# A change to a kernel

A Trainium2 kernel in Tile. Each change is traced through the code before it is run; then its result is given, and at the end why.

## The inputs

From the reference program:

~~~python
kernel_name = 'mk_adj_resnorm_d2_adj_128_ddecc1'
def setup_inputs(seed: int = 0):
    np.random.seed(seed)
    _w = jnp.asarray
    def _rec_inputs():
        import jax
        import jax.numpy as jnp
        _gk = jax.random.key(seed)
        x = -0.0005207 + 1.001 * jax.random.normal(jax.random.fold_in(_gk, 1), (3327, 128), jnp.float32)
        _a = jax.random.bernoulli(jax.random.fold_in(_gk, 2), 0.00120228, (3327, 3327))
        _a = jnp.logical_or(_a, jnp.eye(3327, dtype=bool))
        _af = _a.astype(jnp.float32)
        _af = _af * jax.random.uniform(jax.random.fold_in(_gk, 3), (3327, 3327), jnp.float32, 0.05, 1)
        adj = _af
        return x, adj
    x, adj = _rec_inputs()
    def _L0_gnn_setup():
        import jax, jax.numpy as jnp
        import numpy as np
        N = 16384
        IN_DIM = 128
        OUT_DIM = 128
        def _message(X, A, W):
            deg = jnp.sum(A, axis=1, keepdims=True)
            A_norm = A / jnp.where(deg > 0, deg, 1.0)
            return A_norm @ X @ W
        key = jax.random.key(seed)
        k1, k2, k3, k4 = jax.random.split(key, 4)
        X = jax.random.normal(k1, (N, IN_DIM), dtype=jnp.float32)
        A = jax.random.uniform(k2, (N, N), dtype=jnp.float32)
        W_in = jax.random.normal(k3, (IN_DIM, OUT_DIM), dtype=jnp.float32) / np.sqrt(IN_DIM)
        W_out = jax.random.normal(k4, (IN_DIM, OUT_DIM), dtype=jnp.float32) / np.sqrt(IN_DIM)
        return {'X': X, 'A': A, 'W_in': W_in, 'W_out': W_out}
    _L0_gnn_all = _L0_gnn_setup()
    _L0_gnn_in = {k: v for k, v in _L0_gnn_all.items() if k in ('W_in', 'W_out', )}
    del _L0_gnn_all
    def _L1_gnn_setup():
        import jax, jax.numpy as jnp
        import numpy as np
        N = 1024
        D = 128
        H = 8
        key = jax.random.key(seed)
        ks = jax.random.split(key, 7)
        s = (D * H) ** (-0.5)
        return {'x': jax.random.normal(ks[0], (N, D), dtype=jnp.float32), 'spatial_encoding': jax.random.normal(ks[1], (N, N), dtype=jnp.float32), 'edge_encoding': jax.random.normal(ks[2], (N, N), dtype=jnp.float32), 'Wq': jax.random.normal(ks[3], (D * H, D), dtype=jnp.float32) * s, 'Wk': jax.random.normal(ks[4], (D * H, D), dtype=jnp.float32) * s, 'Wv': jax.random.normal(ks[5], (D * H, D), dtype=jnp.float32) * s, 'Wo': jax.random.normal(ks[6], (D, D * H), dtype=jnp.float32) * s}
    _L1_gnn_all = _L1_gnn_setup()
    _L1_gnn_in = {k: v for k, v in _L1_gnn_all.items() if k in ('Wq', 'Wk', 'Wv', 'Wo', )}
    del _L1_gnn_all
    return {
        "x": x,
        "adj": adj,
        "L0_gnn_W_in": _L0_gnn_in["W_in"],
        "L0_gnn_W_out": _L0_gnn_in["W_out"],
        "L1_gnn_Wq": _L1_gnn_in["Wq"],
        "L1_gnn_Wk": _L1_gnn_in["Wk"],
        "L1_gnn_Wv": _L1_gnn_in["Wv"],
        "L1_gnn_Wo": _L1_gnn_in["Wo"],
    }
~~~

## The kernel

This version passes the check below. Parts that the changes do not touch are left out, as marked.

~~~python
from contextlib import ExitStack
import concourse.bass as bass
import concourse.tile as tile
from concourse import mybir
from concourse._compat import with_exitstack
from concourse.bass import ds
from concourse.masks import make_identity
F32 = mybir.dt.float32
BF16 = mybir.dt.bfloat16
U32 = mybir.dt.uint32
I32 = mybir.dt.int32
AF = mybir.ActivationFunctionType
ALU = mybir.AluOpType
AX = mybir.AxisListType
ENG = mybir.EngineType
PSUM = bass.MemoryType.PSUM
DRAM = bass.MemoryType.DRAM
P = 128
N = 3327
NT = 26
NP = NT * P
D = 128
H = 8
HEADS = D
G = NP * D
NB = 512
BLOCKS = [(n0, min(NB, N - n0)) for n0 in range(0, N, NB)]
GH = 4
NG = HEADS // GH
PARTS = 3
QROWS = [0, 0, 0, 1, 1, 2]
KROWS = [(0, 3), (3, 2), (5, 1)]
KR = 8 * len(QROWS)
VW = H + 1
CW = 10
SLOTS = 16
EPS = 1e-5
LOWEST = -3.0e38
MW = 1024
THIRD = N // 3
QUARTER = 32
STRIPE = 26
PACE = 4
LEAD = 38
TURN = 8
MIXED = (0, 2)
PAIRED = MW
SLOTS_MX = 5
def paired_from(head):
    return -head * N % (2 * D)
def bank_cuts(width):
    return [(c, min(NB, width - c)) for c in range(0, width, NB)]
@with_exitstack
def gnn_layers(ctx: ExitStack, tc: tile.TileContext, x, adj, adjt, w_in, w_out, wq, wk, wv, wo, out):
    nc = tc.nc
    const = ctx.enter_context(tc.tile_pool(name="const", bufs=1))
    dram = ctx.enter_context(tc.tile_pool(name="dram", bufs=1, space=DRAM))
    ident = const.tile([P, P], F32, name="ident")
    make_identity(nc, ident)
    eps = const.tile([P, 1], F32, name="eps")
    nc.vector.memset(eps, EPS)
    x1 = const.tile([P, NT, D], F32, name="x1")
    near = const.tile([P, NT, SLOTS], U32, name="near")
    weight = const.tile([P, NT, SLOTS], F32, name="weight")
    gain = const.tile([P, NT, SLOTS], F32, name="gain")
    bad = const.tile([1, 1], I32, name="bad")
    q_d = dram.tile([PARTS * H, G + N], BF16, name="q_d")
    k_d = dram.tile([PARTS * H, G], BF16, name="k_d")
    kk_d = dram.tile([2 * PARTS * H, G // 2], BF16, name="kk_d")
    v_d = dram.tile([G, VW], F32, name="v_d")
    qf_d = dram.tile([G, H], F32, name="qf_d")
    kf_d = dram.tile([G, H], F32, name="kf_d")
    kn_d = dram.tile([N, HEADS * H], F32, name="kn_d")
    vn_d = dram.tile([N, HEADS * H], F32, name="vn_d")
    ones_d = dram.tile([2, NP], BF16, name="ones_d")
    negmax_d = dram.tile([NG * len(BLOCKS), 2, GH * NB], BF16, name="negmax_d")
    flatmax_d = dram.tile([2, G], BF16, name="flatmax_d")
    o_d = dram.tile([H + 1, G], F32, name="o_d")
    near_d = dram.tile([G, CW], F32, name="near_d")
    def norm_stats(rows, stats, small):
        st = small.tile([P, nc.vector.BN_STATS_DIM], F32, name="st")
        nc.vector.bn_stats(st, rows)
        nc.vector.bn_aggr(stats, st)
    def apply_norm(rows, stats, small, dst):
        nt = rows.shape[1]
        std = small.tile([P, nt], F32, name="std")
        nc.scalar.activation(std, stats[:, :, 1], AF.Sqrt, bias=eps)
        rstd = small.tile([P, nt], F32, name="rstd")
        nc.vector.reciprocal(rstd, std)
        for t in range(nt):
            nc.vector.tensor_scalar(
                dst(t), rows[:, t, :], stats[:, t, 0:1], rstd[:, t : t + 1], op0=ALU.subtract, op1=ALU.mult
            )
    c_att = ExitStack()
    with ExitStack() as c0:
        keep = c0.enter_context(tc.tile_pool(name="keep", bufs=1, side="right"))
        x1t = keep.tile([P, NP], F32, name="x1t")
        ws = {name: keep.tile([P, H * D], F32, name=name) for name in ("wq", "wk", "wv")}
        with ExitStack() as c1:
            first = c1.enter_context(tc.tile_pool(name="first", bufs=1))
            x0 = first.tile([P, NT, D], F32, name="x0")
            nc.sync.dma_start(x0, x.rearrange("(t p) d -> p t d", p=P))
            for name in ("w_in", "w_out"):
                ws[name] = first.tile([P, D], F32, name=name)
            for name, w in (("w_in", w_in), ("w_out", w_out), ("wq", wq), ("wk", wk), ("wv", wv)):
                nc.gpsimd.dma_start(ws[name], w)
            ones = first.tile([2, NP], BF16, name="ones")
# ... lines 108 to 110 left out
            zeros = first.tile([1, G - HEADS * N, CW], F32, name="zeros")
# ... lines 112 to 117 left out
            big = c1.enter_context(tc.tile_pool(name="big", bufs=1))
            rows = c1.enter_context(tc.tile_pool(name="rows", bufs=6))
            small = c1.enter_context(tc.tile_pool(name="small", bufs=2))
            unread = big.tile([P, N], BF16, name="unread")
            count = big.tile([P, NT], F32, name="count")
            below = big.tile([P, NT], F32, name="below")
            top_w = big.tile([P, NT, 3 * 8], F32, name="top_w")
            top_at = big.tile([P, NT, 3 * 8], U32, name="top_at")
            slot = big.tile([P, NT, SLOTS], U32, name="slot")
            recip, yt = {}, {}
            degs = {}
            for name in ("in", "out"):
                degs[name] = big.tile([P, NT], F32, name=f"deg_{name}")
                recip[name] = big.tile([P, NT], F32, name=f"recip_{name}")
            pos = big.tile([P, NT], F32, name="pos")
            def inverse(name, ts):
                deg, r = degs[name][:, ts], recip[name][:, ts]
                nc.vector.scalar_tensor_tensor(pos[:, ts], deg, 0.0, deg, op0=ALU.is_gt, op1=ALU.mult)
                nc.vector.scalar_tensor_tensor(r, deg, 0.0, pos[:, ts], op0=ALU.is_le, op1=ALU.add)
                nc.vector.reciprocal(r, r)
            def mixed(name, t, ps):
                mix = ps.tile([P, D], F32, name="mix")
                nc.tensor.matmul(mix, yt[name][:, t * P : (t + 1) * P], ws[f"w_{name}"], start=True, stop=True)
                nc.vector.scalar_tensor_tensor(
                    x0[:, t, :], mix, recip[name][:, t : t + 1], x0[:, t, :], op0=ALU.mult, op1=ALU.add
                )
            with tc.tile_pool(name="ps_acc", bufs=1, space=PSUM) as ps_acc:
                for name, a, other in (("out", adj, "in"), ("in", adjt, "out")):
                    acc = ps_acc.tile([P, len(BLOCKS), NB], F32, name="acc")
                    deg = degs[other]
                    for t in range(NT):
                        a_t = rows.tile([P, N], F32, name="a_t")
                        (nc.sync, nc.scalar)[t % 2].dma_start(a_t, a[t * P : (t + 1) * P, :])
                        nc.scalar.activation(unread, a_t, AF.Copy, accum_out=deg[:, t : t + 1])
                        for b, (n0, w) in enumerate(BLOCKS):
                            nc.tensor.matmul(acc[:, b, :w], x0[:, t, :], a_t[:, n0 : n0 + w], start=t == 0, stop=t == NT - 1)
                        if name == "in":
                            nc.vector.tensor_reduce(below[:, t : t + 1], a_t, axis=AX.X, op=ALU.min)
                            inverse("out", slice(t, t + 1))
                            mixed("out", t, ps_acc)
                            continue
                        nc.scalar.activation(unread, a_t, AF.Sign, accum_out=count[:, t : t + 1])
                        for c in range(3):
                            part = a_t[:, c * THIRD : (c + 1) * THIRD]
                            nc.vector.max(top_w[:, t, 8 * c : 8 * c + 8], part)
                            nc.vector.max_index(top_at[:, t, 8 * c : 8 * c + 8], top_w[:, t, 8 * c : 8 * c + 8], part)
                        nc.vector.max(weight[:, t, :8], top_w[:, t, :])
                        nc.vector.max_index(slot[:, t, :8], weight[:, t, :8], top_w[:, t, :])
                        rest = small.tile([P, 3 * 8], F32, name="rest")
                        nc.vector.match_replace(rest, weight[:, t, :8], top_w[:, t, :], 0.0)
                        nc.vector.max(weight[:, t, 8:], rest)
                        nc.vector.max_index(slot[:, t, 8:], weight[:, t, 8:], rest)
                    yt[name] = big.tile([P, NP], F32, name=f"yt_{name}")
# ... lines 171 to 175 left out
            where = big.tile([P, NT, SLOTS], F32, name="where")
            slot_f = big.tile([P, NT, SLOTS], F32, name="slot_f")
            nc.vector.tensor_copy(slot_f, slot)
            at_f = big.tile([P, NT, 3 * 8], F32, name="at_f")
            nc.vector.tensor_copy(at_f, top_at)
            for c in range(1, 3):
                nc.vector.tensor_scalar(at_f[:, :, 8 * c : 8 * c + 8], at_f[:, :, 8 * c : 8 * c + 8], float(c * THIRD), None, op0=ALU.add)
            place = big.tile([P, 3 * 8], F32, name="place")
            for c in range(3 * 8):
                nc.gpsimd.memset(place[:, c : c + 1], float(c))
            for t0 in range(0, NT, 2):
                these = slice(t0, t0 + 2)
                shape = [P, 2, SLOTS, 3 * 8]
                hit = small.tile(shape, F32, name="hit")
# ... lines 190 to 195 left out
                nc.vector.tensor_mul(hit, hit, at_f[:, these, None, :].to_broadcast(shape))
                nc.vector.tensor_reduce(where[:, these, :], hit, axis=AX.X, op=ALU.add)
            nc.vector.tensor_scalar(where, where, float(N - 1), None, op0=ALU.min)
            nc.vector.tensor_copy(near, where)
            with tc.tile_pool(name="ps_mix", bufs=2, space=PSUM) as ps_mix:
                stats = big.tile([P, NT, 2], F32, name="stats")
# ... lines 202 to 205 left out
                for t0 in range(0, NT, 4):
                    tr = ps_mix.tile([P, 4, P], F32, name="tr")
# ... lines 208 to 211 left out
                over = small.tile([P, NT], F32, name="over")
                used = small.tile([P, NT, SLOTS], F32, name="used")
                nc.vector.tensor_scalar(used, weight, 0.0, None, op0=ALU.is_gt)
                nc.vector.tensor_reduce(over, used, axis=AX.X, op=ALU.add)
                nc.vector.tensor_tensor(over, over, count, op=ALU.not_equal)
                nc.vector.tensor_scalar(below, below, -1.0, 0.0, op0=ALU.mult, op1=ALU.max)
                nc.vector.tensor_add(over, over, below)
                nc.vector.tensor_tensor(used[:, :, 1:], where[:, :, 1:], where[:, :, : SLOTS - 1], op=ALU.is_equal)
                nc.vector.tensor_mul(used[:, :, 1:], used[:, :, 1:], weight[:, :, 1:])
                twice = small.tile([P, NT], F32, name="twice")
                nc.vector.tensor_reduce(twice, used[:, :, 1:], axis=AX.X, op=ALU.max)
                nc.vector.tensor_add(over, over, twice)
                most = small.tile([P, 1], F32, name="most")
                nc.vector.reduce_max(most, over, axis=AX.X)
                mark = small.tile([P, 1], F32, name="mark")
                nc.vector.tensor_scalar(mark, most, 0.0, None, op0=ALU.is_gt)
                ones = small.tile([P, 1], F32, name="ones")
                nc.vector.memset(ones, 1.0)
                marks = ps_mix.tile([1, 1], F32, name="marks", bufs=1)
                nc.tensor.matmul(marks, mark, ones, start=True, stop=True)
                nc.vector.tensor_copy(bad, marks)
        early = c_att.enter_context(tc.tile_pool(name="early", bufs=1))
        load = c_att.enter_context(tc.tile_pool(name="load", bufs=2))
        q_pool = []
        coming = {}
        def load_group(g):
            k = k_st[g % 2]
            v4 = load.tile([P, GH, NT, VW], F32, name="v4")
            heads = k_d[:, g * GH * N : g * GH * N + GH * N]
            pairs = []
            for slot, parts in KROWS:
                src = heads[: H * parts].rearrange("r (j n) -> r j n", j=GH)
                pairs.append((k[H * slot : H * slot + H * parts, :, :N], src))
                rows = slice(64 + H * slot, 64 + H * slot + H * parts)
                for j in range(GH):
                    if j not in MIXED:
                        pairs.append((k[rows, j, :N], src[:, j]))
                        continue
                    n0 = paired_from(g * GH + j)
                    at = ((g * GH + j) * N + n0) // 2
                    for s in range(2):
                        pairs.append(
                            (
                                k[rows, j, s * PAIRED // 2 : (s + 1) * PAIRED // 2],
                                kk_d.rearrange("(a d h) x -> d a h x", a=PARTS, d=2)[s, :parts, :, at : at + PAIRED // 2],
                            )
                        )
                    if n0:
                        pairs.append((k[rows, j, PAIRED : PAIRED + n0], src[:, j, :n0]))
                    pairs.append((k[rows, j, PAIRED + n0 : N], src[:, j, PAIRED + n0 :]))
            for j in range(GH):
                at = (g * GH + j) * N
                pairs.append((v4[:, j, :, :], v_d[at : at + NP, :].rearrange("(t p) w -> p t w", p=P)))
            coming[g] = pairs
            return k, v4
        def load_queries(g, b):
            n0, w = BLOCKS[b]
            wp = -(-w // P) * P
            q = q_pool[0].tile([P, GH, NB], BF16, name="q_st")
            at = g * GH * N + n0
            pairs = coming[g, b] = []
            for base in (0, 64):
                for slot, part in enumerate(QROWS):
                    r = base + H * slot
                    src = q_d[part * H : (part + 1) * H, at : at + GH * N].rearrange("h (j n) -> h j n", j=GH)
                    pairs.append((q[r : r + H, :, :wp], src[:, :, :wp]))
            return q
        groups, queries = {}, {}
        def group_of(g):
            if g not in groups:
                groups[g] = load_group(g)
            return groups[g]
        def queries_of(g, b):
            if (g, b) not in queries:
                queries[g, b] = load_queries(g, b)
            return queries[g, b]
        def begin(what):
            nc.sync.dma_start(*coming[what].pop(0))
            if not coming[what]:
                del coming[what]
        def begin_all(what):
            while what in coming:
                begin(what)
        def begin_next():
            if coming:
                begin(min(coming, key=lambda what: not isinstance(what, tuple)))
        k_st = [early.tile([P, GH, NP], BF16, name="k_st0")]
        for j in range(GH):
            nc.sync.dma_start(k_st[0][KR : KR + 2, j, :], ones_d)
        with ExitStack() as c1:
            stage = c1.enter_context(tc.tile_pool(name="stage", bufs=2, side="right"))
            vbuf = c1.enter_context(tc.tile_pool(name="vbuf", bufs=1, side="right"))
            ps_pr = c1.enter_context(tc.tile_pool(name="ps_pr", bufs=4, space=PSUM))
            v_sb = [vbuf.tile([P, D, VW], F32, name=f"v_sb{i}") for i in range(2)]
            for v in v_sb:
                nc.gpsimd.memset(v, 1.0)
            def mixed_keys(s, full, sb):
                pairs = full.rearrange("p h (c a) -> p h c a", a=2)
                both = stage.tile([P, 2, H, D // 2], F32, name="both")
                nc.gpsimd.tensor_add(both[:, 0], pairs[:, :, :, 0], pairs[:, :, :, 1])
                nc.gpsimd.tensor_sub(both[:, 1], pairs[:, :, :, 0], pairs[:, :, :, 1])
                left = stage.tile([P, 2, H, D // 2], F32, name="left", bufs=3)
                nc.scalar.mul(sb[:, 0, :, :, s], both, 0.5)
                nc.vector.scalar_tensor_tensor(left, both, 0.5, sb[:, 0, :, :, s], op0=ALU.mult, op1=ALU.subtract)
                nc.scalar.copy(sb[:, 1, :, :, s], left)
                nc.vector.tensor_sub(sb[:, 2, :, :, s], left, sb[:, 1, :, :, s])
            def store_mixed(t, sb):
                for head in range(HEADS):
                    if head % GH not in MIXED:
                        continue
                    first = (head * N + paired_from(head)) // (2 * D)
                    p0, p1 = max(first, t * P), min(first + PAIRED // (2 * D), (t + 1) * P)
                    while p0 < p1:
                        n = 1 << (p1 - p0).bit_length() - 1
                        nc.sync.dma_start(
                            kk_d[:, p0 * D : (p0 + n) * D].rearrange("r (p c) -> p r c", p=n),
                            sb[p0 - t * P : p0 - t * P + n].rearrange("p a d h s c -> p (a d h) (s c)"),
                        )
                        p0 += n
            for t in range(NT // 2):
                g = slice(2 * t * P * D, 2 * (t + 1) * P * D)
                parts_of = {}
                for name in ("wq", "wk"):
                    parts_of[name] = stage.tile([P, PARTS, H, 2, D], BF16, name="parts", bufs=3)
                both_sb = stage.tile([P, PARTS, 2, H, 2, D // 2], BF16, name="both_sb")
                for s in range(2):
                    for name in ("wq", "wk", "wv"):
                        pr = ps_pr.tile([P, H * D], F32, name="pr")
                        rows = x1t[:, 2 * t * P : 2 * (t + 1) * P].rearrange("d (p s) -> d s p", s=2)[:, s]
                        for c, w in bank_cuts(H * D):
                            nc.tensor.matmul(pr[:, c : c + w], rows, ws[name][:, c : c + w], start=True, stop=True)
                        if name == "wv":
                            v = v_sb[s]
# ... lines 345 to 347 left out
                        full = stage.tile([P, H, D], F32, name="full", bufs=4)
                        nc.scalar.mul(full.rearrange("p h c -> p (h c)"), pr, 0.5 * D**-0.5 if name == "wq" else 1.0)
                        flat = stage.tile([P, D, H], F32, name="flat", bufs=3)
                        if name == "wq":
                            nc.gpsimd.tensor_copy(flat, full.rearrange("p h c -> p c h"))
                        else:
                            nc.scalar.copy(flat, pr.rearrange("p (h c) -> p c h", h=H))
                        nc.gpsimd.dma_start(
                            (qf_d if name == "wq" else kf_d)[g, :].rearrange("(p s c) h -> p s c h", p=P, s=2)[:, s], flat
                        )
                        if name == "wk":
# ... lines 359 to 362 left out
                        left = stage.tile([P, H, D], F32, name="left", bufs=3)
# ... lines 364 to 367 left out
                        if s:
                            nc.sync.dma_start(
                                (q_d if name == "wq" else k_d)[:, g].rearrange("r (p c) -> p r c", p=P),
                                sb.rearrange("p a h s c -> p (a h) (s c)"),
                            )
                group_of(0)
                for _ in range(4 if t else 0):
                    begin_next()
            nc.scalar.activation(gain, weight, AF.Exp, scale=-2.0)
            nc.vector.tensor_scalar(gain, gain, -1.0, 1.0, op0=ALU.mult, op1=ALU.add)
    with c_att as c1:
        fixed = c1.enter_context(tc.tile_pool(name="fixed", bufs=1))
        q_pool.append(c1.enter_context(tc.tile_pool(name="q_pool", bufs=5)))
        work = c1.enter_context(tc.tile_pool(name="work", bufs=2))
        probs = c1.enter_context(tc.tile_pool(name="probs", bufs=16))
        side = c1.enter_context(tc.tile_pool(name="side", bufs=1))
        ps_e = c1.enter_context(tc.tile_pool(name="ps_e", bufs=3, space=PSUM))
        ps_m = c1.enter_context(tc.tile_pool(name="ps_m", bufs=2, space=PSUM))
        ps_o = c1.enter_context(tc.tile_pool(name="ps_o", bufs=1, space=PSUM))
        k_st.append(fixed.tile([P, GH, NP], BF16, name="k_st1"))
        for j in range(GH):
            nc.sync.dma_start(k_st[1][KR : KR + 2, j, :], ones_d)
        mxs = [fixed.tile([P, NB // P, GH, SLOTS_MX], F32, name=f"mx{i}") for i in range(2)]
        for mx in mxs:
            nc.vector.memset(mx, LOWEST)
        def items_of(mx, i):
            plain = {
                j: [([(j, c)], [(j, c + NB)], "all", [mx[:, i, j, c // MW : c // MW + 1]]) for c in range(0, 3 * MW, MW)]
                for j in range(GH)
            }
            for n, j in enumerate(MIXED):
                at = lambda slot: mx[:, i, j, slot : slot + 1]
                yield [(j, PAIRED // 2)], [(j, PAIRED)], "size", [at(1)]
                yield [(j, 0)], [(j, PAIRED + NB)], "sums", [at(0), at(3)]
                yield plain[j][2]
                yield from plain[j + 1]
            yield [(0, 3 * MW), (1, 3 * MW)], [(2, 3 * MW), (3, 3 * MW)], "tails", [mx[:, i, :, SLOTS_MX - 1]]
        def maxima():
            for g in range(NG):
                for b, (n0, w) in enumerate(BLOCKS):
                    ntl = -(-w // P)
                    k, _ = group_of(g)
                    q = queries_of(g, b)
# ... lines 411 to 417 left out
                    for i in range(ntl):
                        for n, item in enumerate(items_of(mx, i)):
                            turn()
                            if n % 2 or ntl < NB // P:
                                begin_next()
                            yield (k, q, i, *item)
                    late.append([1, lowest, (g, b, q, mx)])
            for _ in range(TURN + 4):
                turn()
                yield None
        late = []
        def turn():
            for entry in late:
                entry[0] -= 1
            while late and late[0][0] < 0:
                _, part, args = late.pop(0)
                part(*args)
        def lowest(g, b, q, mx):
            ntl = -(-BLOCKS[b][1] // P)
            nm = work.tile([P, GH, NB // P], F32, name="nm")
            nc.vector.tensor_reduce(
                nm[:, :, :ntl], mx[:, :ntl].rearrange("p i j c -> p j i c"), axis=AX.X, op=ALU.max, negate=True
            )
            two = work.tile([P, 2, GH, NB // P], BF16, name="two")
            if ntl < NB // P:
                nc.gpsimd.memset(two, 0.0)
            nc.gpsimd.tensor_copy(two[:, 0, :, :ntl], nm[:, :, :ntl])
            nc.gpsimd.tensor_sub(two[:, 1, :, :ntl], nm[:, :, :ntl], two[:, 0, :, :ntl])
            late.append([TURN, to_queries, (g, b, q, two)])
        def to_queries(g, b, q, two):
            n0, w = BLOCKS[b]
            turned = work.tile([P, 32], BF16, name="turned")
# ... lines 450 to 460 left out
            )
        sizes = []
        def max_item(item):
            k, q, i, *banks, kind, dst = item
            m = ps_m.tile([P, MW], F32, name="m")
            tail = N - 3 * MW
            for n, bank in enumerate(banks):
                width = NB if len(bank) == 1 else tail
                for x, (j, c0) in enumerate(bank):
                    at = n * NB + x * NB // 2
                    nc.tensor.matmul(
                        m[:, at : at + width],
                        q[64 : 64 + KR, j, i * P : (i + 1) * P],
                        k[64 : 64 + KR, j, c0 : c0 + width],
                        start=True,
                        stop=True,
                    )
                yield
            if kind == "size":
                sizes.append(work.tile([P, NB], F32, name="size"))
                taken = nc.scalar.activation(sizes[-1], m[:, :NB], AF.Abs)
            yield
            if kind == "sums":
                larger = work.tile([P, NB], F32, name="larger")
                nc.vector.tensor_tensor_reduce(
                    larger, sizes.pop(0), m[:, :NB], scale=1.0, scalar=LOWEST, op0=ALU.add, op1=ALU.max, accum_out=dst[0]
                )
            src = m if kind == "all" else m[:, NB:]
            if kind == "tails":
                src = m.rearrange("p (n c) -> p n c", n=GH)[:, :, :tail]
            reduced = nc.vector.tensor_reduce(dst[-1], src, axis=AX.X, op=ALU.max)
            if kind == "size":
                tc.declare_no_dep(reduced.ins, taken.ins, reason="they read two banks of one tile")
            yield
        def by_node():
            for n0 in range(0, N, STRIPE):
                n = min(STRIPE, N - n0)
                for flat, table in ((kf_d, kn_d), (v_d[:, :H], vn_d)):
                    nc.sync.dma_start(
                        table[n0 : n0 + n, :].rearrange("n (d h) -> d n h", h=H),
                        flat[: HEADS * N, :].rearrange("(d n) h -> d n h", n=N)[:, n0 : n0 + n, :],
                    )
                    yield
        def neighbours():
            wanted = [(table, t, i) for t in range(NT) for table in (kn_d, vn_d) for i in range(SLOTS)]
            gathered = []
            def gather():
                while wanted and len(gathered) < 3:
                    table, t, i = wanted.pop(0)
                    rows = side.tile([P, HEADS, H], F32, name="near_rows", bufs=4)
                    nc.gpsimd.indirect_dma_start(
                        rows.rearrange("p d h -> p (d h)"), None, table, bass.IndirectOffsetOnAxis(ap=near[:, t, i : i + 1], axis=0)
                    )
                    gathered.append(rows)
                return gathered.pop(0)
            pieces = []
            def cuts(t):
                last = min(P, N - t * P)
                whole = [(p0, QUARTER) for p0 in range(0, P, QUARTER)]
                return whole if last == P else [*whole[:-1], (96, 16), (112, last - 112)]
            def load(t):
                qn = side.tile([P, HEADS, H], F32, name="qn", bufs=2)
                nodes = qf_d[: HEADS * N, :].rearrange("(d n) h -> n d h", n=N)
                if len(cuts(t)) > P // QUARTER:
                    nc.gpsimd.memset(qn, 0.0)
                for p0, n in cuts(t):
                    pieces.append((qn[p0 : p0 + n], nodes[t * P + p0 : t * P + p0 + n]))
                return qn
            def store(t, acc):
                nodes = near_d[: HEADS * N, :].rearrange("(d n) w -> n d w", n=N)
                for p0, n in cuts(t):
                    pieces.append((nodes[t * P + p0 : t * P + p0 + n], acc[p0 : p0 + n]))
            def transfer():
                if pieces:
                    nc.sync.dma_start(*pieces.pop(0))
            qn = load(0)
            while pieces:
                transfer()
            stored = None
            for t in range(NT):
                s = side.tile([P, SLOTS, HEADS], F32, name="s")
                for i in range(SLOTS):
                    kg = gather()
                    prod = side.tile([P, HEADS, H], F32, name="prod", bufs=2)
                    nc.gpsimd.tensor_mul(prod, qn, kg)
                    half = side.tile([P, HEADS, H // 2], F32, name="half")
                    nc.gpsimd.tensor_add(half, prod[:, :, :4], prod[:, :, 4:])
                    quarter = side.tile([P, HEADS, H // 4], F32, name="quarter")
                    nc.gpsimd.tensor_add(quarter, half[:, :, :2], half[:, :, 2:])
                    nc.gpsimd.tensor_add(s[:, i, :], quarter[:, :, 0], quarter[:, :, 1])
                    nc.gpsimd.tensor_scalar(s[:, i, :], s[:, i, :], weight[:, t, i : i + 1], 1.0, op0=ALU.add, op1=ALU.mult)
                    if i == SLOTS // 2 and stored:
                        store(*stored)
                    transfer()
                    yield
                yield
                acc = side.tile([P, HEADS, CW], F32, name="acc", bufs=2)
                top = side.tile([P, HEADS], F32, name="top")
                m8 = side.tile([P, SLOTS // 2, HEADS], F32, name="prod", bufs=2)
                for i in (0, 4):
                    nc.vector.tensor_max(m8[:, i : i + 4], s[:, i : i + 4], s[:, 8 + i : 12 + i])
                    yield
                nc.vector.tensor_max(m8[:, :4], m8[:, :4], m8[:, 4:])
                yield
                nc.vector.tensor_max(m8[:, :2], m8[:, :2], m8[:, 2:4])
                nc.vector.tensor_max(top, m8[:, 0], m8[:, 1])
                yield
                nc.gpsimd.tensor_copy(acc[:, :, CW - 1], top)
                nc.gpsimd.tensor_sub(s, s, top[:, None, :].to_broadcast([P, SLOTS, HEADS]))
                yield
                for i in range(0, SLOTS, 4):
                    yield
                    nc.scalar.activation(s[:, i : i + 4], s[:, i : i + 4], AF.Exp, scale=2.0)
                nc.gpsimd.tensor_mul(s, s, gain[:, t, :, None].to_broadcast([P, SLOTS, HEADS]))
                sums = side.tile([P, SLOTS // 2, HEADS], F32, name="prod", bufs=2)
                nc.gpsimd.tensor_add(sums, s[:, : SLOTS // 2, :], s[:, SLOTS // 2 :, :])
                nc.gpsimd.tensor_add(sums[:, :4], sums[:, :4], sums[:, 4:])
                nc.gpsimd.tensor_add(sums[:, :2], sums[:, :2], sums[:, 2:4])
                nc.gpsimd.tensor_add(acc[:, :, H], sums[:, 0], sums[:, 1])
                if t + 1 < NT:
                    qn = load(t + 1)
                yield
                for i in range(SLOTS):
                    vg = gather()
# ... lines 585 to 587 left out
                    else:
                        prod = side.tile([P, HEADS, H], F32, name="prod", bufs=2)
                        nc.gpsimd.tensor_mul(prod, vg, share)
                        nc.gpsimd.tensor_add(acc[:, :, :H], acc[:, :, :H], prod)
                    transfer()
                    yield
                stored = (t, acc)
            store(*stored)
            while pieces:
                transfer()
                yield
        stream = maxima()
        beside = (x for stage in (by_node(), neighbours()) for x in stage)
        with tc.manual_schedule(engines={ENG.PE, ENG.Activation, ENG.DVE, ENG.Pool, ENG.SP}):
            def next_item():
                item = next(stream, None)
                return max_item(item) if item is not None else iter(())
            for _ in range(2 * LEAD):
                for _ in next_item():
                    pass
            o = ps_o.tile([P, NB], F32, name="o")
            nc.vector.memset(o, 0.0)
            waiting = []
            def products(now, half):
                if not waiting or waiting[0][0] > now - 2:
                    return
                _, (g, v4, t, pt, e, n0), parts = waiting[0]
                if t == 0 and half == 0:
                    return
                c, w = parts.pop(0)
                for j in range(GH):
                    nc.tensor.matmul(
# ... lines 620 to 625 left out
                if t == NT - 1:
                    o_sb = work.tile([P, NB], F32, name="o_sb")
                    nc.scalar.copy(o_sb[:, :w], o[:, :w])
                    for j in range(GH):
                        at = (g * GH + j) * N + n0
                        nc.sync.dma_start(o_d[:, at : at + w], o_sb[32 * j : 32 * j + H + 1, :w])
                if not parts:
                    waiting.pop(0)
            total = 0
            for g in range(NG):
                for b, (n0, w) in enumerate(BLOCKS):
                    k, v4 = group_of(g)
                    q = queries_of(g, b)
                    per = 1 if w == NB else 2
                    for t in range(NT):
                        pt = P if t < NT - 1 else P - (NP - N)
                        e = []
                        for j0 in range(0, GH, 2 * per):
                            m = next_item()
                            banks = []
                            for y in range(2):
                                next(m, None)
                                bank = ps_e.tile([P, per, NB // per], F32, name="e_ps")
                                for j in range(per):
# ... lines 650 to 655 left out
                                    )
                                banks.append(bank)
                            for bank in banks:
                                es = probs.tile([P, per, NB // per], F32, name="es")
                                nc.scalar.activation(es[:pt, :, :w], bank[:pt, :, :w], AF.Exp, scale=2.0)
                                e += [es[:, j, :] for j in range(per)]
                                next(m, None)
# ... lines 663 to 665 left out
                        if per == 2:
                            products(total, 1)
                        size = NB // 2 if 0 < t < NT - 1 else NB
                        waiting.append((total, (g, v4, t, pt, e, n0), [(c, min(size, w - c)) for c in range(0, w, size)]))
                        total += 1
                        if total % PACE == 0:
# ... lines 672 to 676 left out
    def last(c1, quotients):
        keep = c1.enter_context(tc.tile_pool(name="keep3", bufs=1))
        load = c1.enter_context(tc.tile_pool(name="load3", bufs=3))
        small = c1.enter_context(tc.tile_pool(name="small3", bufs=2))
        ps_t = c1.enter_context(tc.tile_pool(name="ps_t3", bufs=2, space=PSUM))
        ps_y = c1.enter_context(tc.tile_pool(name="ps_y", bufs=2, space=PSUM))
        wo_sb = keep.tile([P, H, D], F32, name="wo_sb")
        nc.scalar.dma_start(wo_sb, wo)
        x2 = keep.tile([P, NT, D], F32, name="x2")
        nc.vector.memset(x2[:, NT - 1, :], 0.0)
        stats = keep.tile([P, NT, 2], F32, name="stats3")
        for t in range(NT):
            pt = P if t < NT - 1 else P - (NP - N)
            o_t = load.tile([P, H + 1, D], F32, name="o_t")
            nc.sync.dma_start(o_t, o_d[:, t * P * D : (t + 1) * P * D].rearrange("h (p c) -> p h c", c=D))
            quotients(load, small, t, pt, o_t)
            tr = ps_t.tile([P, H, P], F32, name="tr")
            for h in range(H):
                nc.tensor.transpose(tr[:, h, :pt], o_t[:pt, h, :], ident[:pt, :pt])
            ot = load.tile([P, H, P], F32, name="ot")
            nc.scalar.copy(ot[:, :, :pt], tr[:, :, :pt])
            y = ps_y.tile([P, D], F32, name="y")
# ... lines 699 to 702 left out
        y_sb = keep.tile([P, NT, D], F32, name="y_sb")
# ... lines 704 to 708 left out
    def divide(small, pt, o_t):
        rs = small.tile([P, D], F32, name="rs")
        nc.vector.reciprocal(rs[:pt], o_t[:pt, H, :])
        nc.vector.tensor_mul(o_t[:pt, :H, :], o_t[:pt, :H, :], rs[:pt, None, :].to_broadcast([pt, H, D]))
    def joined(load, small, t, pt, o_t):
        g = slice(t * P * D, (t + 1) * P * D)
        c_t = load.tile([P, 2, D], BF16, name="c_t")
        nc.sync.dma_start(c_t, flatmax_d[:, g].rearrange("a (p c) -> p a c", c=D))
        n_t = load.tile([P, D, CW], F32, name="n_t")
        nc.sync.dma_start(n_t, near_d[g, :].rearrange("(p c) w -> p c w", c=D))
        gap = small.tile([P, D], F32, name="gap")
        nc.vector.tensor_add(gap[:pt], n_t[:pt, :, CW - 1], c_t[:pt, 0, :])
        nc.vector.tensor_add(gap[:pt], gap[:pt], c_t[:pt, 1, :])
        scales = small.tile([P, 2, D], F32, name="scales")
        nc.scalar.activation(scales[:pt, 0, :], gap[:pt], AF.Relu)
        nc.scalar.activation(scales[:pt, 1, :], gap[:pt], AF.Relu, scale=-1.0)
        nc.scalar.activation(scales[:pt], scales[:pt], AF.Exp, scale=-2.0)
        sums = small.tile([P, 2, D], F32, name="sums")
        nc.vector.tensor_mul(sums[:pt, 0, :], o_t[:pt, H, :], scales[:pt, 0, :])
        nc.vector.tensor_mul(sums[:pt, 1, :], n_t[:pt, :, H], scales[:pt, 1, :])
        nc.vector.tensor_add(sums[:pt, 0, :], sums[:pt, 0, :], sums[:pt, 1, :])
        nc.vector.reciprocal(sums[:pt, 1, :], sums[:pt, 0, :])
        nc.vector.tensor_mul(scales[:pt], scales[:pt], sums[:pt, 1:2, :].to_broadcast([pt, 2, D]))
        nc.vector.tensor_mul(o_t[:pt, :H, :], o_t[:pt, :H, :], scales[:pt, 0:1, :].to_broadcast([pt, H, D]))
        more = load.tile([P, H, D], F32, name="more", bufs=2)
# ... lines 734 to 747 left out
def general_stacks(nc, load, q_d, k_d, at, n0, w):
    k4 = load.tile([P, 2, NP], BF16, name="k4")
    q4 = load.tile([P, 2, NB], BF16, name="q4")
    for j in range(GH):
        r0, y = 64 * (j % 2), j // 2
        for slot, parts in KROWS:
            r = r0 + H * slot
            nc.sync.dma_start(k4[r : r + H * parts, y, :], k_d[: H * parts, ds(at + j * N, NP)])
        for slot, part in enumerate(QROWS):
            r = r0 + H * slot
            nc.sync.dma_start(q4[r : r + H, y, :w], q_d[part * H : (part + 1) * H, ds(at + j * N + n0, w)])
    return k4, q4
@with_exitstack
def general_maxima(ctx, tc, adj, q_d, k_d, ident, dram):
    nc = tc.nc
    negmax_d = dram.tile([2, G], BF16, name="general_negmax_d")
    adj_pool = ctx.enter_context(tc.tile_pool(name="g_adj", bufs=1))
    load = ctx.enter_context(tc.tile_pool(name="g_load", bufs=2))
    work = ctx.enter_context(tc.tile_pool(name="g_work", bufs=2))
    ps_s = ctx.enter_context(tc.tile_pool(name="g_ps_s", bufs=3, space=PSUM))
    ps_t = ctx.enter_context(tc.tile_pool(name="g_ps_t", bufs=2, space=PSUM))
    cuts = [(m0, min(MW, N - m0)) for m0 in range(0, N, MW)]
    for n0, w in BLOCKS:
        ntl = -(-w // P)
        a_n = adj_pool.tile([P, NB // P, N], F32, name="a_n")
        for i in range(ntl):
            nc.sync.dma_start(a_n[:, i, :], adj[n0 + i * P : n0 + (i + 1) * P, :])
        with tc.For_i(0, NG, 1) as it:
            k4, q4 = general_stacks(nc, load, q_d, k_d, it * (GH * N), n0, ntl * P)
            mx = work.tile([P, GH, ntl, len(cuts)], F32, name="mx")
            for i in range(ntl):
                for c, (m0, mw) in enumerate(cuts):
                    for j in range(GH):
                        r = slice(64 * (j % 2), 64 * (j % 2) + KR)
                        s = ps_s.tile([P, MW], F32, name="s")
# ... lines 783 to 790 left out
                        full = work.tile([P, MW], F32, name="full")
# ... lines 792 to 801 left out
            nm = work.tile([P, GH * ntl], F32, name="nm")
            nc.vector.tensor_reduce(nm, mx.rearrange("p j i c -> p (j i) c"), axis=AX.X, op=ALU.max, negate=True)
            tr = ps_t.tile([GH * ntl, P], F32, name="tr")
            nc.tensor.transpose(tr, nm, ident)
            two = [work.tile([GH * ntl, P], BF16, name=f"two{a}") for a in range(2)]
# ... lines 807 to 823 left out
def general_sums(ctx, tc, adjt, q_d, k_d, v_d, ones_d, negmax_d, o_d):
    nc = tc.nc
    adj_pool = ctx.enter_context(tc.tile_pool(name="g_adjt", bufs=1))
    load = ctx.enter_context(tc.tile_pool(name="g_load2", bufs=2))
    probs = ctx.enter_context(tc.tile_pool(name="g_probs", bufs=6))
    work = ctx.enter_context(tc.tile_pool(name="g_work2", bufs=2))
    ps_s = ctx.enter_context(tc.tile_pool(name="g_ps_s2", bufs=3, space=PSUM))
    ps_o = ctx.enter_context(tc.tile_pool(name="g_ps_o", bufs=2, space=PSUM))
    for n0, w in BLOCKS:
        a_m = adj_pool.tile([P, NT, NB], F32, name="a_m")
# ... lines 834 to 837 left out
        with tc.For_i(0, NG, 1) as it:
            k4, q4 = general_stacks(nc, load, q_d, k_d, it * (GH * N), n0, w)
            v4 = load.tile([P, GH, NT, VW], F32, name="v4")
# ... lines 841 to 846 left out
            o = ps_o.tile([P, NB], F32, name="o")
            pending = None
            for t in range(NT + 1):
                now = []
                if t < NT:
                    pt = P if t < NT - 1 else P - (NP - N)
                    for j0 in range(0, GH, 2):
                        s = ps_s.tile([P, 2, NB], F32, name="s")
# ... lines 855 to 857 left out
                        e = probs.tile([P, 2, NB], F32, name="e")
# ... lines 859 to 871 left out
            o_sb = work.tile([P, NB], F32, name="o_sb")
# ... lines 873 to 876 left out
def kernel(x, adj, L0_gnn_W_in, L0_gnn_W_out, L1_gnn_Wq, L1_gnn_Wk, L1_gnn_Wv, L1_gnn_Wo):
# ... lines 878 to 880 left out
    def padded(a):
        full = np.zeros((NP, a.shape[1]), a.dtype)
        full[:N] = a
        return full
    def by_component(w):
        return np.asarray(w).reshape(D, H, D).transpose(2, 1, 0).reshape(D, H * D)
# ... lines 887 to 900 left out
    args = [nc.dram_tensor(k, v.shape, mybir.dt.from_np(v.dtype), kind="ExternalInput").ap() for k, v in arrays.items()]
    out = nc.dram_tensor("out_dram", (N, D), F32, kind="ExternalOutput").ap()
# ... lines 903 to 907 left out
~~~

## The check

Each version is built for the chip and then run in the instruction-level simulator with its race detector on. The run must end, and the outputs must be finite and agree with the reference within bounds. A version can fail by a data race, a semaphore race, a deadlock, NaN or inf, wrong values, a read of memory that it has not written, or a refusal by the build. The simulator fills memory that was never written with NaN and refuses most reads of bytes that still belong to an earlier tile. Tile gives a tile its slot at its first write; tiles of one tag take their slots in the order in which the code first writes them, while other ready work may be reordered; a deadlock over slots is found when the kernel is built.

## Change 1, to the kernel above

~~~diff
--- before.py
+++ after.py
@@ -44,7 +44,8 @@
 LEAD = 38
 TURN = 8
 MIXED = (0, 2)
-PAIRED = MW
+PAIRED = 768
+HALF = PAIRED // 2
 SLOTS_MX = 5
 def paired_from(head):
     return -head * N % (2 * D)
@@ -248,17 +249,19 @@
                         pairs.append((k[rows, j, :N], src[:, j]))
                         continue
                     n0 = paired_from(g * GH + j)
+                    n1 = n0 + PAIRED + NB - HALF
                     at = ((g * GH + j) * N + n0) // 2
-                    for s in range(2):
+                    for s, c0 in ((1, 0), (0, NB)):
                         pairs.append(
                             (
-                                k[rows, j, s * PAIRED // 2 : (s + 1) * PAIRED // 2],
-                                kk_d.rearrange("(a d h) x -> d a h x", a=PARTS, d=2)[s, :parts, :, at : at + PAIRED // 2],
+                                k[rows, j, c0 : c0 + HALF],
+                                kk_d.rearrange("(a d h) x -> d a h x", a=PARTS, d=2)[s, :parts, :, at : at + HALF],
                             )
                         )
+                    pairs.append((k[rows, j, HALF:NB], src[:, j, n0 + PAIRED : n1]))
                     if n0:
-                        pairs.append((k[rows, j, PAIRED : PAIRED + n0], src[:, j, :n0]))
-                    pairs.append((k[rows, j, PAIRED + n0 : N], src[:, j, PAIRED + n0 :]))
+                        pairs.append((k[rows, j, NB + HALF : NB + HALF + n0], src[:, j, :n0]))
+                    pairs.append((k[rows, j, NB + HALF + n0 : N], src[:, j, n1:]))
             for j in range(GH):
                 at = (g * GH + j) * N
                 pairs.append((v4[:, j, :, :], v_d[at : at + NP, :].rearrange("(t p) w -> p t w", p=P)))
@@ -397,8 +400,8 @@
             }
             for n, j in enumerate(MIXED):
                 at = lambda slot: mx[:, i, j, slot : slot + 1]
-                yield [(j, PAIRED // 2)], [(j, PAIRED)], "size", [at(1)]
-                yield [(j, 0)], [(j, PAIRED + NB)], "sums", [at(0), at(3)]
+                yield [(j, 0)], [(j, MW)], "size", [at(1)]
+                yield [(j, NB)], [(j, MW + NB)], "sums", [at(0), at(3)]
                 yield plain[j][2]
                 yield from plain[j + 1]
             yield [(0, 3 * MW), (1, 3 * MW)], [(2, 3 * MW), (3, 3 * MW)], "tails", [mx[:, i, :, SLOTS_MX - 1]]
@@ -477,15 +480,15 @@
                     )
                 yield
             if kind == "size":
-                sizes.append(work.tile([P, NB], F32, name="size"))
-                taken = nc.scalar.activation(sizes[-1], m[:, :NB], AF.Abs)
+                sizes.append(work.tile([P, HALF], F32, name="size"))
+                taken = nc.scalar.activation(sizes[-1], m[:, :HALF], AF.Abs)
             yield
             if kind == "sums":
-                larger = work.tile([P, NB], F32, name="larger")
+                larger = work.tile([P, HALF], F32, name="larger")
                 nc.vector.tensor_tensor_reduce(
-                    larger, sizes.pop(0), m[:, :NB], scale=1.0, scalar=LOWEST, op0=ALU.add, op1=ALU.max, accum_out=dst[0]
+                    larger, sizes.pop(0), m[:, :HALF], scale=1.0, scalar=LOWEST, op0=ALU.add, op1=ALU.max, accum_out=dst[0]
                 )
-            src = m if kind == "all" else m[:, NB:]
+            src = m if kind == "all" else m[:, HALF:]
             if kind == "tails":
                 src = m.rearrange("p (n c) -> p n c", n=GH)[:, :, :tail]
             reduced = nc.vector.tensor_reduce(dst[-1], src, axis=AX.X, op=ALU.max)
~~~

### Trace

1. The diff, hunk by hunk.
- Constants: `PAIRED` goes 1024 to 768, `HALF` = 384. This reaches `store_mixed`, `load_group`, `items_of` and `max_item`.
- `load_group`: new column layout of `k[rows, j]`, rows 64 and up, for `j` in `MIXED`; one more DMA per slot and mixed head; new `n1`.
- `items_of`: "size" takes key columns 0 and 1024, "sums" takes 512 and 1536.
- `max_item`: tags `size` and `larger` shrink to [128, 384]. The Abs and the fused reduce read `m[:, :384]`; `src` becomes `m[:, 384:]`. The `declare_no_dep` line stays.

2. Does the new layout fill every column? `N` = 3327 = 13·256 − 1, so `paired_from(head)` = head mod 256 = head. `n1` = n0 + 768 + 512 − 384 = n0 + 896.
- Columns 0:384 take `s` = 1, the differences (`tensor_sub(both[:, 1], ...)`).
- Columns 512:896 take `s` = 0, the sums.
- Columns 384:512 take keys n0+768 to n0+896, 128 on each side.
- Columns 896:896+n0 take keys 0 to n0.
- Columns 896+n0:3327 take keys n1:3327, width 2431 − n0 on each side.

Head 0: n0 = 0, the short DMA is skipped, the last covers 896:3327. Head 66: columns 896:962, then 962:3327 from keys 962 on. Head 126: 896:1022, then 1022:3327. The paired columns stand for keys n0 to n0+768. Each key appears once and columns 0:3327 are written without overlap.

3. Are the `kk_d` bytes written before they are read? `at` = (head·3327 + n0)/2 = head·1664 = 13·head·128. In `store_mixed`, `first` = head·3328/256 = 13·head, and the range is `PAIRED // (2 * D)` = 3 partitions in place of 4. Each partition writes `D` = 128 columns: 13·head·128 onward, 384 columns, exactly `at : at + HALF`. The `while` loop splits 3 into n = 2, then n = 1. Head 126: `first` = 1638, inside tile 12 (1536 to 1664), read end 209664 + 384 = 210048, below `G // 2` = 212992. The call of `store_mixed` is left out; the printed ranges match.

4. Do the maxima still cover all keys? "size": bank 0 of `m` holds key columns 0:512, bank 1 holds 1024:1536. "sums": 512:1024 and 1536:2048. `plain[j][2]` covers 2048:3072 and "tails" the last 255.
- `sizes[-1]` = |differences| over `m[:, :384]`.
- In "sums", `m[:, :384]` is key columns 512:896, the sums, and sum + |difference| is the larger of each pair, into slot 0.
- "size" reduces `m[:, 384:]`, key columns 384:512 and 1024:1536, into slot 1.
- "sums" reduces key columns 896:1024 and 1536:2048 into slot 3.

All plain columns are met once and no paired column enters a plain maximum. Both matmuls write 512 columns with `start=True`, so all 1024 columns of `m` are written. In value terms the change is right.

5. Which PSUM banks do the reads touch? `m = ps_m.tile([P, MW], F32)` is 4096 bytes per partition: columns 0:512 in one bank, 512:1024 in the next. For kind "size":
- ScalarE: `nc.scalar.activation(sizes[-1], m[:, :HALF], AF.Abs)` reads bytes 0 to 1536, first bank, all 128 partitions.
- VectorE: `nc.vector.tensor_reduce(dst[-1], src, ...)` with `src = m[:, HALF:]` reads bytes 1536 to 4096, that is the last 512 bytes of the first bank and all of the second.

Before the change the split was at `NB`, byte 2048, the bank edge. Now both engines read the first bank on all four quadrants. The Trainium skill, page "PSUM — Partial Sum Buffer", states that two different engines on one bank and quadrant at once raise a collision error, a ScalarE read against a VectorE read included, and also when their columns are disjoint. So these two reads need an order.

6. Does anything order them? Tile would put a dependency between two engines that touch one bank of a tile. The code removes it for exactly this pair: `tc.declare_no_dep(reduced.ins, taken.ins, reason="they read two banks of one tile")`. That reason held at the 512 split and is false at 384. The other routes are tested on the first item, g = 0, b = 0, i = 0, j = 0, run by `for _ in range(2 * LEAD)`.
- The reduce waits for both matmuls; the Abs waits for the first, perhaps both. Both waits are on TensorE, and neither matmul waits on this Abs.
- The reduce writes `mx[:, 0, 0, 1:2]` and does not read `size`, so no data edge joins them.
- The VectorE instructions ahead of the reduce are earlier work such as the `mx` memsets, none of which follows this Abs.
- The first VectorE instruction that waits on the Abs is the `tensor_tensor_reduce` of the next item, through `sizes.pop(0)`. It is written after the reduce.
- The `yield` between the two calls orders tracing only. `manual_schedule` fixes the order within each engine, and the Trainium skill, page "Trainium Architecture — The Big Picture", states that engines run in parallel and synchronize only through semaphores.

Nothing joins the pair: an unordered ScalarE read and VectorE read of one PSUM bank. It repeats for j = 0 and j = 2 on every row tile of every block and group, up to g = 31, b = 6, i = 1.

7. Kind "sums": both readers of `m` are VectorE instructions, `m[:, :384]` and then `m[:, 384:]`. One engine cannot collide with itself, and the fused reduce has one PSUM input, with `size` in SBUF, which is legal. The plain reduce spans two banks, which trn2 allows in one instruction. Shapes agree at [128, 384].

8. Remaining places. The extra pair adds 3 × 2 = 6 DMAs to `coming[g]`. How they are drained in `maxima` is partly in lines left out, and is not guessed at. SBUF use falls by 512 bytes per slot of `size` and of `larger`; PSUM use is unchanged. Slot counts and write order of both tags are as before, so no slot cycle is added.

9. Weighing. Layout, bounds, initialisation and values close in steps 2 to 4. The build has no illegal operand to refuse. The fault of steps 5 and 6 is in the dependency graph itself and so holds on every schedule, from the first "size" item of the attention stage. The doubt left is whether the detector flags two reads at disjoint columns of one bank; the explicit `declare_no_dep` with its two-bank reason indicates that this pairing is tracked by bank. The forecast is a PSUM bank conflict between the Abs and the reduce, reported as a data race.

Verdict before the run: it fails with a data race (chance of passing: 14 in 100).

### Result

The version failed with a data race.

~~~text
PsumBankConflict: PSUM bank conflict (core 0): Activation READ(m_2868) and the earlier DVE READ(m_2868) both use PSUM bank 3, partitions 0-31, and nothing orders them: the earlier instruction is DVE instruction #771 and engine Activation is only synchronized with DVE instructions through #768.
Prior Instruction I-2873 : DVE TensorReduce wait:S[PE_49]>=601 out=[dt.float32@mx0_2848_set+1:[[80, 128], [1, 1]]] in=[dt.float32@m_2868_set+384:[[1024, 128], [1, 640]]] op=AluOpType.max axis=AxisListType.X  update:S[DVE_49]++1
Current Instruction I-2872 : ACT Activation wait:S[PE_49]>=601 out=[dt.float32@size_2871_set:[[384, 128], [1, 384]]] in=[dt.float32@m_2868_set:[[1024, 128], [1, 384]], 0, 1, 0] func=ActivationFunctionType.Abs  update:S[Activation_49]++1
~~~

## Trying a fix

Steps 5 and 6 found this: DVE #771 reads `m_2868` from column 384 while `Activation` reads its first 384 columns, both in bank 3, synchronized only through #768. The pair needs an order; removing the false `declare_no_dep` restores it and keeps the 384 split.

~~~diff
--- before.py
+++ after.py
@@ -493,6 +493,4 @@
                 src = m.rearrange("p (n c) -> p n c", n=GH)[:, :, :tail]
             reduced = nc.vector.tensor_reduce(dst[-1], src, axis=AX.X, op=ALU.max)
-            if kind == "size":
-                tc.declare_no_dep(reduced.ins, taken.ins, reason="they read two banks of one tile")
             yield
         def by_node():
~~~

With the exemption gone, Tile makes the reduce wait for the Abs, which is written first and waits on nothing later, so the new edge follows the code's order and closes no cycle. Tiles and slots stay as they are. The six extra DMAs for each group remain a small risk, since part of their draining is left out. The values closed in steps 2 to 4, so a pass is likely. Chance of passing: 90 in 100.

The patched version passed the check.

The run confirms that the reported conflict is gone and that values and layout pass; it was not made on a chip. The patch cures the fault: Tile's own dependency now orders the two reads. It gives up the overlap of the Abs with the reduce, also for the reduce's 512 columns in the second bank, and keeps all of change 1. The printed code shows no other `declare_no_dep` to mend.

## Why change 1 failed

The rule that decides the case comes from the Trainium skill, page "PSUM — Partial Sum Buffer": two engines may not use one bank and quadrant at once, even as two readers at disjoint columns. Before the change the exemption was harmless, because the split at `NB` fell on the bank edge.

A chip would be harmed too (not run): one semaphore count releases both reads, so overlap is likely, and that page reports status 1004 and wrong read data.

The trace in hindsight. Steps 5 and 6 decided it. One phrase in step 7 is too wide: "One engine cannot collide with itself". Two TensorE writes from different row tiles into one bank and quadrant at the same time do collide; the conclusion holds for the two VectorE reads.

The result settles step 9's doubt: disjoint reads in one bank are flagged. It also settles step 6's "perhaps both": the Abs has the same wait, 601, as the reduce. The output `mx0_2848_set+1` is slot 1 of i = 0, j = 0, likely the first "size" item. Steps 3 and 8 left the `store_mixed` call and the draining in `maxima` open; the patched version leaves both as they were and passes. No second fault showed.

To carry over. When a change moves the column at which two engines split a PSUM tile, recompute in bytes which 2 KiB banks each operand touches, and test any `declare_no_dep` on that pair against its stated reason.
